# A change to a kernel

A Trainium2 kernel in raw Bass. Each change is traced through the code before it is run; then its result is given, and at the end why.

## The inputs

The reference program's inputs, by name, type and shape:

~~~text
x: float32 [16, 128, 256]
fside_S2_0: float32 [128]
ctx_2048: float32 [16, 128, 256]
L0_attn_W_Q: float32 [16, 256, 128]
L0_attn_b_Q: float32 [16, 128]
L0_attn_W_K: float32 [16, 256, 128]
L0_attn_b_K: float32 [16, 128]
L0_attn_W_V: float32 [16, 256, 128]
L0_attn_b_V: float32 [16, 128]
L0_attn_W_O: float32 [16, 128, 256]
L0_attn_b_O: float32 [256]
L0_xattn_k: float32 [16, 256]
L0_ffn_gate_w: float32 [16, 256]
L0_ffn_expert_gate_up: float32 [16, 352, 256]
L0_ffn_expert_down: float32 [16, 256, 176]
L0_ffn_shared_gate_up: float32 [1408, 256]
L0_ffn_shared_down: float32 [256, 704]
L0_ffn_shared_gate_vec: float32 [1, 256]
~~~

## The kernel

This version passes the check below. Parts that the changes do not touch are left out, as marked.

~~~python
import numpy as np
import concourse.bass as bass
from concourse import mybir
from contextlib import ExitStack
F32 = mybir.dt.float32
F32R = mybir.dt.float32r
ALU = mybir.AluOpType
ACT = mybir.ActivationFunctionType
AX = mybir.AxisListType
BATCH, SEQ, D = 16, 128, 256
HEADS, DH = 16, 128
PAIRS = HEADS // 2
GB = 4
GROUPS = BATCH // GB
GT = GB * SEQ
CH = D // 128
# ... lines 17 to 23 left out
HB = BATCH // 2
EXPERTS, TOPK, INTER, SHARED = 16, 4, 176, 704
IREST = INTER - 128
SBLK = 2 * SHARED // 128
SCH = (SHARED + 127) // 128
SLAST = SHARED - 128 * (SCH - 1)
LG = EXPERTS + 2
TOKENS = BATCH * SEQ
# ... lines 32 to 45 stand in the diff
        def bank(name):
            return ctx.enter_context(nc.psum_tensor(name, [128, 512], F32))
        def sem(name):
            return ctx.enter_context(nc.semaphore(name))
        banks = [bank(f"bank{i}") for i in range(8)]
        x = sb("x", [128, BATCH + 1, D])
        ident = sb("ident", [128, 128])
# ... lines 53 to 58 left out
        actx = ExitStack()
        xhat = sb("xhat", [128, GB, D], c=actx)
        xt_hi = sb("xt_hi", [128, CH, GT], F32R, actx)
        xt_lo = sb("xt_lo", [128, CH, GT], F32R, actx)
        raw = [sb(f"raw{i}", [128, PW], c=actx) for i in range(2)]
        w_hi = sb("w_hi", [128, PAIRS, CH, PW], F32R, actx)
        w_lo = sb("w_lo", [128, PAIRS, CH, PW], F32R, actx)
        wo = sb("wo", [128, HEADS, D], c=actx)
        bqk = sb("bqk", [128, PAIRS, 4], c=actx)
        bv = sb("bv", [128, HEADS], c=actx)
        bo = sb("bo", [128, D], c=actx)
        const = sb("const", [128, D], c=actx)
        trig = sb("trig", [128, 2, GB, SEQ], c=actx)
        mask = sb("mask", [128, SEQ], c=actx)
        turn_all = [sb(f"turn{m}", [128, 4, GT], c=actx) for m in range(2)]
        turn = [[t[:, i, :] for i in range(4)] for t in turn_all]
        rot = [[sb(f"rot{m}{h}", [128, GT], c=actx) for h in range(2)] for m in range(2)]
        v = [sb(f"v{i}", [128, GB, 2 * DH], c=actx) for i in range(2)]
        prob = [sb(f"prob{h}", [128, GB, SEQ], c=actx) for h in range(2)]
        prob_t = [sb(f"prob_t{h}", [128, GB, SEQ], c=actx) for h in range(2)]
        z_t = [sb(f"z_t{h}", [128, GB, SEQ], c=actx) for h in range(2)]
        negmax = sb("negmax", [128, 2, GB], c=actx)
        total = sb("total", [128, 2, GB], c=actx)
        rtotal = sb("rtotal", [128, 2, GB], c=actx)
        bv_wide = [*prob_t, *z_t]
        proj = banks[0:2]
        score = banks[2:4]
        pt_bank, zt_bank = banks[4], banks[5]
# ... lines 87 to 93 stand in the diff
        xn = sb("xn", [128, GB, D], c=bctx)
        vcs = sb("vcs", [128, GB, D], c=bctx)
        v_t = sb("v_t", [128, CH, BATCH, SEQ], c=bctx)
        c_t = sb("c_t", [128, CH, BATCH, SEQ], c=bctx)
        o_t = sb("o_t", [128, CH, BATCH, SEQ], c=bctx)
        toep = [sb(f"toep{i}", [128, D], c=bctx) for i in range(2)]
# ... lines 100 to 105 left out
        bctx.close()
        cctx = ExitStack()
        gue_hi = sb("gue_hi", [128, EXPERTS, CH, 2 * INTER], F32R, cctx)
        gus_hi = sb("gus_hi", [128, CH, SBLK * 128], F32R, cctx)
# ... lines 110 to 123 stand in the diff
        dctx = ExitStack()
        gue_raw = sb("gue_raw", [128, EXPERTS, CH, 2 * INTER], c=dctx)
        gus_raw = sb("gus_raw", [128, CH, SBLK * 128], c=dctx)
        dctx.close()
        gue_lo = sb("gue_lo", [128, EXPERTS, CH, 2 * INTER], F32R, ectx)
        gus_lo = sb("gus_lo", [128, CH, SBLK * 128], F32R, ectx)
        dctx = ExitStack()
        toep_all = sb("toep_all", [128, FILTERS, D], c=dctx)
        dctx.close()
        dne = sb("dne", [128, EXPERTS, 2, D], c=ectx)
        dns = sb("dns", [128, SCH, D], c=ectx)
        sctx = ExitStack()
        sg = [sb(f"sg{i}", [128, GT], c=sctx) for i in range(2)]
# ... lines 137 to 143 stand in the diff
        sctx.close()
        sb("shared_work", [128, 4 * GT], c=ectx)
        gate = sb("gate", [128, CH, LG], c=ectx)
# ... lines 147 to 158 stand in the diff
        topf = sb("topf", [128, GB, 8], c=ectx)
        hit = [sb(f"hit{i}", [128, GB, TOPK, EXPERTS], BF16, ectx) for i in range(2)]
        place = sb("place", [128, GB, TOPK, EXPERTS], c=ectx)
        chosen = sb("chosen", [128, GB, EXPERTS], BF16, ectx)
        run = sb("run", [128, BATCH + 1, EXPERTS], BF16, ectx)
        pos = sb("pos", [128, GB, EXPERTS], c=ectx)
        destf = sb("destf", [128, GB, TOPK], c=ectx)
        dest = sb("dest", [128, BATCH * TOPK], U32, ectx)
        expw = sb("expw", [128, BATCH, TOPK + 1], c=ectx)
        wsum = sb("wsum", [128, BATCH], c=ectx)
        weight = sb("weight", [128, BATCH, TOPK], c=ectx)
        share = sb("share", [128, BATCH], c=ectx)
        cnt = sb("cnt", [128, EXPERTS], c=ectx)
        ntile = sb("ntile", [128, EXPERTS], c=ectx)
        ends = sb("ends", [128, EXPERTS], c=ectx)
        before = sb("before", [128, EXPERTS], c=ectx)
        skipped = sb("skipped", [128, EXPERTS], c=ectx)
        slot = sb("slot", [128, 2], c=ectx)
        table = sb("table", [2, 128], I32, ectx)
        ectx.close()
# ... lines 179 to 246 left out
        zero_ready = sem("zero_ready")
        zero_filled = sem("zero_filled")
        xh_ready = sem("xh_ready")
# ... lines 250 to 268 left out
        slot_ready = sem("slot_ready")
        slot_turned = sem("slot_turned")
        table_ready = sem("table_ready")
# ... lines 272 to 277 left out
        et_ready = sem("et_ready")
# ... lines 279 to 285 left out
        ey_ready = sem("ey_ready")
        ey_taken = sem("ey_taken")
        comb_done = sem("comb_done")
# ... lines 289 to 295 stand in the diff
            for p in range(PAIRS):
                step(0, p, lambda k, p=p: p >= k, True)
            with eng.Fori(1, GROUPS) as g:
                for p in range(PAIRS):
# ... lines 300 to 303 left out
        def _(sp):
            sp.dma_start(x[:, 0:GB, :], x_in[:, 0:GB, :]).then_inc(x_in_sem[0], 16)
            sp.dma_start(ident[:], ident_in).then_inc(small_loaded, 16)
            n = 0
            for p in range(PAIRS):
# ... lines 309 to 314 left out
                if p == 0:
# ... lines 316 to 319 left out
                    sp.dma_start(bo[:], bo_in.partition_broadcast(128)).then_inc(small_loaded, 16)
                    for g in range(1, GROUPS):
                        sp.dma_start(x[:, g * GB:(g + 1) * GB, :],
# ... lines 323 to 328 stand in the diff
            sp.wait_ge(acc_taken, 2 * GROUPS)
            sp.dma_start(skip[:], skip_in).then_inc(skip_loaded, 16)
            sp.dma_start(same[:], same_in).then_inc(skip_loaded, 16)
            sp.dma_start(turned[:], turned_in).then_inc(conv_loaded, 16)
            sp.dma_start(toep_all[:], bass.AP(tensor=kpad_in.tensor, offset=kpad_in.offset + 1,
                                              ap=[[1, 128], [SEQ + D, FILTERS], [1, D]])).then_inc(conv_loaded, 16)
# ... lines 335 to 337 left out
            sp.wait_ge(zero_filled, 16 * (ROWS // FILL))
            sp.dma_start(gate[:], gate_in).then_inc(consts_loaded, 16)
            sp.dma_start(count[:], count_in).then_inc(consts_loaded, 16)
            sp.dma_start(route[:], route_in).then_inc(consts_loaded, 16)
# ... lines 342 to 350 left out
            for g in range(GROUPS):
                sp.wait_ge(scattered[g], 16 * GB * TOPK)
            sp.wait_ge(table_ready, 1)
            def slot_rows(s):
# ... lines 355 to 374 stand in the diff
        def halves(step, eng):
            step(0, 0, True)
            step(1, 1, True)
# ... lines 378 to 383 left out
        def _(pe):
# ... lines 385 to 395 left out
            def transpose_probs(s, h, live):
# ... lines 397 to 401 left out
                for b in range(GB):
                    last = nc.tensor.transpose(pt_bank[:, b * 128:(b + 1) * 128],
                                               prob[h][:, b, :], ident[:])
                last.then_inc(pt_ready, 1)
            def weigh_values(s, p, h, first):
                pe.wait_ge(pt_taken, s * 2 - 4 + h + 1)
                if not (first and p == 2 and h == 0):
# ... lines 409 to 414 left out
            def step(g, p, live, first):
                s = g * PAIRS + p
                if live(1):
                    q = (p - 1) % PAIRS
# ... lines 419 to 427 left out
                if p == 0 and live(0):
                    pe.wait_ge(xhat_ready, g * GB + GB)
                    for c in range(CH):
                        if not first and c == 0:
                            pe.wait_ge(qk_used, s * 4)
                        if not first and c == 1:
                            pe.wait_ge(v_taken, s * 2 - 1)
                        for b in range(GB):
                            last = nc.tensor.transpose(proj[c][:, b * 128:(b + 1) * 128],
                                                       xhat[:, b, c * 128:(c + 1) * 128], ident[:])
                        last.then_inc(xt_ready, 1)
                if live(3):
                    r = (p - 3) % PAIRS
                    pe.wait_ge(zt_taken, s * 2 - 4)
                    if r == 0:
                        if first:
# ... lines 444 to 446 left out
                    for b in range(GB):
                        for h in range(2):
                            last = nc.tensor.matmul(
                                acc[b // 2][:, (b % 2) * D:(b % 2 + 1) * D], z_t[h][:, b, :],
                                wo[:, 2 * r + h, :], start=(r == 0 and b % 2 == 0 and h == 0),
                                stop=(r == PAIRS - 1 and h == 1), skip_group_check=True)
                    last.then_inc(wo_done, 1)
                for h in range(2):
                    if live(2):
                        transpose_probs(s, h, live)
                        if h == 1:
                            weigh_values(s, p, 0, first)
# ... lines 459 to 469 left out
                if live(2):
                    weigh_values(s, p, 1, first)
                for i, col in enumerate((QE, QO, KE, KO)):
                    if live(0):
                        if first and i == 0:
# ... lines 475 to 561 left out
            def token_transpose(g):
                pe.wait_ge(xh_ready, GB * (g + 1))
# ... lines 564 to 584 left out
            def token_ranks(g):
# ... lines 586 to 590 left out
                nc.tensor.matmul(o, count[:, 0, :], chosen[:].rearrange("p b e -> p (b e)"),
                                 start=True, stop=False)
                last = nc.tensor.matmul(o, count[:, 1, :],
                                        run[:, GB * g:GB * (g + 1), :].rearrange("p b e -> p (b e)"),
                                        start=False, stop=True)
                if g == GROUPS - 1:
                    last = nc.tensor.matmul(banks[1][:, 128:128 + EXPERTS], count[:, 1, :], run[:, BATCH, :],
                                            start=False, stop=True, skip_group_check=True)
                last.then_inc(rank_ready, 1)
            def product3(o, parts, at=0):
                n = len(parts)
                for i, (lh, ll, rh, rl) in enumerate(parts):
                    nc.tensor.matmul(o, lh, rh, start=(i == 0 and at == 0), stop=False, skip_group_check=True)
                    nc.tensor.matmul(o, lh, rl, start=False, stop=False, skip_group_check=True)
                    last = nc.tensor.matmul(o, ll, rh, start=False, stop=(i == n - 1), skip_group_check=True)
# ... lines 606 to 624 left out
            def shared_down(g, i):
# ... lines 626 to 632 left out
                for b in range(GB):
                    last = nc.tensor.matmul(banks[6 + b // 2][:, (b % 2) * D:(b % 2 + 1) * D],
                                            hs[n % 2][lo:128, b * 128:(b + 1) * 128], dns[lo:128, i, :],
                                            start=(i == 0 and b % 2 == 0), stop=(i == SCH - 1), skip_group_check=True)
                last.then_inc(hm_used, 1)
            def slot_transpose(s):
                pe.wait_ge(xe_loaded[s % 4], 16 * (s // 4 + 1))
                if s >= 2:
                    pe.wait_ge(eh_lo_done, s - 1)
                for c in range(CH):
                    last = nc.tensor.transpose(banks[s % 2][:, c * 128:(c + 1) * 128],
                                               xe[s % 4][:, c * 128:(c + 1) * 128], ident[:])
                last.then_inc(et_ready, 1)
# ... lines 646 to 654 left out
            def slot_turn(s):
# ... lines 656 to 658 left out
                nc.tensor.transpose(banks[4 + s % 2][:, 0:128], eh[s % 2][:, 0:128], ident[:])
                nc.tensor.transpose(banks[4 + s % 2][0:IREST, 128:256], eh[s % 2][:, 128:INTER],
                                    ident[:]).then_inc(eht_ready, 1)
            def slot_down(s, e):
                pe.wait_ge(eht_taken, s + 1)
                if s >= 2:
                    pe.wait_ge(ey_taken, s - 1)
                o = banks[6 + s % 2][:, 0:D]
# ... lines 667 to 670 left out
            def slot_expert(s):
                return bass.ds(pe.value_load(table[0:1, s:s + 1], min_val=0, max_val=EXPERTS - 1), 1)
# ... lines 673 to 678 left out
            for g in range(GROUPS - 1):
# ... lines 680 to 688 left out
                        token_transpose(g + 1)
                        token_logits(g + 1)
                    if g and i == 3:
                        token_ranks(g + 1)
# ... lines 693 to 698 stand in the diff
            pe.wait_ge(acc_added, GB * (GROUPS - 1))
            pe.wait_ge(gue_hi_done, EXPERTS)
            pe.wait_ge(gue_lo_done, EXPERTS)
            slot_transpose(0)
            slot_transpose(1)
            experts = [slot_expert(0), None, None, None]
            for s in range(SLOTS + 2):
                if s < SLOTS:
                    slot_up(s, experts[s % 4])
                if s + 1 < SLOTS:
                    experts[(s + 1) % 4] = slot_expert(s + 1)
                if s + 2 < SLOTS:
# ... lines 711 to 713 left out
                if 1 <= s <= SLOTS:
                    slot_turn(s - 1)
            pe.wait_ge(ey_taken, SLOTS)
# ... lines 717 to 722 left out
        def _(act):
# ... lines 724 to 732 left out
            def step(g, p, live, first):
                s = g * PAIRS + p
# ... lines 735 to 741 left out
                if first and p == 1:
# ... lines 743 to 754 left out
                        act.wait_ge(xt_ready, g * 2 + c + 1)
                        nc.scalar.copy(xt_hi[:, c, :], proj[c][:]).then_inc(xt_hi_done, 1)
                if live(2):
                    exps(1)
# ... lines 759 to 769 stand in the diff
                        if i < 2:
                            act.wait_ge(pt_ready, s * 2 - 4 + h + 1)
                            if live(3):
                                act.wait_ge(zt_ready, s * 2 - 6 + h + 1)
# ... lines 774 to 780 left out
            nc.scalar.activation(warm[:], ident[:, 0:1], ACT.Sqrt)
# ... lines 782 to 802 left out
            def toep_step(f, i, first):
                if not first:
                    act.wait_ge(y_ready, f * 4 - 4)
                src = toep_all[:, i, :] if first else toep_all[:, bass.ds(f, 1), :].rearrange("p a n -> p (a n)")
# ... lines 807 to 832 left out
            nc.scalar.activation(warm[:], ident[:, 0:1], ACT.Sqrt)
# ... lines 834 to 853 left out
            def slot_high(s):
                act.wait_ge(et_ready, s + 1)
                if s >= 2:
                    act.wait_ge(eup_ready, s - 1)
                nc.scalar.copy(xe_hi[s % 2][:], banks[s % 2][:, 0:D].rearrange("p (c t) -> p c t", c=CH)).then_inc(eh_hi_done, 1)
# ... lines 859 to 872 left out
            for s in range(SLOTS + 1):
                if s < SLOTS:
                    slot_silu(s)
                if s + 2 < SLOTS:
                    slot_high(s + 2)
# ... lines 878 to 885 stand in the diff
        def _(pool):
            nc.gpsimd.memset(x[:, BATCH, :], 0.0)
            nc.gpsimd.memset(mv[:, BATCH, :], 0.0)
            nc.gpsimd.memset(rstd[:, BATCH:BATCH + 1], 0.0).then_inc(spare_set, 1)
            nc.gpsimd.memset(zeros[:], 0.0).then_inc(zero_ready, 1)
            pool.wait_ge(small_loaded, SMALL)
            for i in range(4):
                nc.gpsimd.tensor_copy(bv_wide[i][:],
                                      bv[:, 4 * i:4 * i + 4].unsqueeze(2).to_broadcast([128, 4, 128])).then_inc(bv_spread, 1)
            pool.wait_ge(bv_spread, 4)
            def step(g, p, live, first):
                s = g * PAIRS + p
                for m in range(2):
# ... lines 899 to 903 left out
                    if m == 1 and live(1):
                        pool.wait_ge(rtotal_ready, s * 2 - 1)
                        nc.gpsimd.tensor_tensor(prob[0][:], prob[0][:],
                                                rtotal[:, 0, :].unsqueeze(2).to_broadcast([128, GB, SEQ]),
                                                ALU.mult).then_inc(prob_ready[0], 1)
                        pool.wait_ge(prob_ready[0], s)
                if p == 5 and live(0):
                    pool.wait_ge(const_ready, 1)
                    pool.wait_ge(xhat_ready, g * GB + GB)
                    xg = x[:, 0:GB, :] if first else x[:, bass.ds(g * GB, GB), :]
                    nc.gpsimd.tensor_tensor(xg, xg, const[:].unsqueeze(1).to_broadcast([128, GB, D]),
                                            ALU.add).then_inc(const_added, 1)
                    pool.wait_ge(const_added, g + 1)
            def pool_rot(m, s):
# ... lines 918 to 920 left out
                nc.gpsimd.tensor_tensor(rot[m][1][64:128, :], turn[m][1][64:128, :], turn[m][2][64:128, :],
                                        ALU.add).then_inc(rot_pool, 1)
                pool.wait_ge(rot_pool, s * 4 + 2 * m + 2)
            attention(step, pool)
            with pool.Fori(0, GROUPS // 2) as n:
                for i in range(2):
                    for j in range(2):
                        g = n * 2 + i
                        pool.wait_ge(skip_taken, g * 2 + j + 1)
                        xs = x[:, bass.ds(g * GB + 2 * j, 2), :]
                        nc.gpsimd.tensor_tensor(xs, xs, skip_term(i, j), ALU.add).then_inc(skip_added, 1)
            pool.wait_ge(vt_taken, 2 * GROUPS)
            pool.wait_ge(ct_taken, 2 * GROUPS)
            def kv_step(f, i, first):
                for half in range(2):
                    u = f * 2 + half
                    if not (first and i == 0):
                        pool.wait_ge(y_ready, u * 2 - 2)
                    ch = slice(i * RANKS, (i + 1) * RANKS) if first else bass.ds(f * RANKS, RANKS)
                    bs = slice(half * HB, (half + 1) * HB)
                    for c in range(CH):
                        nc.gpsimd.tensor_tensor(
                            kv[half][c][:],
                            v_t[:, c, bs, ch].unsqueeze(3).to_broadcast([128, HB, RANKS, RANKS]),
                            c_t[:, c, bs, ch].unsqueeze(2).to_broadcast([128, HB, RANKS, RANKS]),
                            ALU.mult).then_inc(kv_ready, 1)
            pool.wait_ge(skip_added, 2 * GROUPS)
            halves(kv_step, pool)
            pool.wait_ge(zero_filled, 16 * (ROWS // FILL))
            for g in range(GROUPS):
                pool.wait_ge(dest_ready, g + 1)
                for b in range(GB):
                    for k in range(TOPK):
                        n = (g * GB + b) * TOPK + k
# ... lines 955 to 973 stand in the diff
            def token_stats(k, lo, hi, early=0):
                done = counts[0]
                for b in range(max(lo, early), hi):
# ... lines 977 to 986 left out
                nc.vector.tensor_scalar(v, mv[:, lo:hi, 1], EPS, None, ALU.add).then_inc(var_ready, 1)
# ... lines 988 to 990 left out
                nc.vector.tensor_tensor(n, r, r, ALU.mult).then_inc(newton_done, 1)
                dve.wait_ge(newton_done, 4 * k + 1)
                nc.vector.tensor_tensor(n, n, v, ALU.mult).then_inc(newton_done, 1)
                dve.wait_ge(newton_done, 4 * k + 2)
                nc.vector.tensor_scalar(n, n, -0.5, 1.5, ALU.mult, ALU.add).then_inc(newton_done, 1)
                dve.wait_ge(newton_done, 4 * k + 3)
                nc.vector.tensor_tensor(r, r, n, ALU.mult).then_inc(newton_done, 1)
                dve.wait_ge(newton_done, 4 * k + 4)
            def normalise(dst, b, done):
                nc.vector.tensor_scalar(dst, x[:, bass.ds(b, 1), :].rearrange("p a n -> p (a n)"),
                                        mv[:, bass.ds(b, 1), 0:1].rearrange("p a n -> p (a n)"),
                                        rstd[:, bass.ds(b, 1)], ALU.subtract, ALU.mult).then_inc(done, 1)
# ... lines 1003 to 1008 left out
            def step(g, p, live, first):
                s = g * PAIRS + p
                if p == 0 and live(0):
# ... lines 1012 to 1015 left out
                    if first:
                        split_lo(0)
                        split_lo(1)
                if first and p == 1:
# ... lines 1020 to 1024 left out
                if first and p < PAIRS - 1:
                    split_lo(2 * p + 2)
                    split_lo(2 * p + 3)
                if p == PAIRS - 1 and live(0):
                    dve.wait_ge(xt_ready, g * 2 + 2)
                    ahead = (g + 1) % GROUPS
                    for b in range(GB):
                        normalise(xhat[:, b, :], ahead * GB + b, xhat_ready)
                for m in range(2):
                    t = turn[m]
                    if live(0):
                        for i in range(2):
# ... lines 1037 to 1040 left out
                            last = nc.vector.scalar_tensor_tensor(
                                turn_all[m][:, 2 * i:2 * i + 2, :], qk_bank[2 * m + i][:].unsqueeze(1).to_broadcast([128, 2, GT]),
                                bqk[:, p, 2 * m + i:2 * m + i + 1],
                                trig[:].rearrange("p a b t -> p a (b t)"), ALU.add, ALU.mult)
                            last.then_inc(qk_used, 1)
                if live(1):
                    for h in range(2):
                        dve.wait_ge(s_ready, s * 2 - 2 + h + 1)
                        nc.vector.scalar_tensor_tensor(
                            prob[h][:], score[h][:].rearrange("p (b t) -> p b t", b=GB), SCALE,
                            mask[:].unsqueeze(1).to_broadcast([128, GB, SEQ]), ALU.mult, ALU.add).then_inc(s_taken, 1)
                        dve.wait_ge(s_taken, s * 2 - 2 + h + 1)
                        nc.vector.tensor_reduce(negmax[:, h, :], prob[h][:], AX.X, ALU.max, negate=True).then_inc(max_ready, 1)
                if p == 2 and live(3):
                    for i in range(2):
                        dve.wait_ge(wo_done, g * PAIRS)
                        dve.wait_ge(const_added, g)
                        xs = x[:, bass.ds(g * GB - GB + 2 * i, 2), :]
                        nc.vector.tensor_tensor(xs, acc[i][:].rearrange("p (b n) -> p b n", b=2), xs,
                                                ALU.add).then_inc(acc_taken, 1)
# ... lines 1061 to 1063 left out
                for m in range(2):
# ... lines 1065 to 1073 left out
                    if live(0):
                        nc.vector.tensor_tensor(rot[m][0][64:128, :], t[1][0:64, :], t[2][0:64, :],
                                                ALU.add).then_inc(rot_dve, 1)
                if live(1):
                    totals(1)
                    dve.wait_ge(rtotal_ready, s * 2)
                    nc.vector.tensor_tensor(prob[1][:], prob[1][:],
                                            rtotal[:, 1, :].unsqueeze(2).to_broadcast([128, GB, SEQ]),
                                            ALU.mult).then_inc(prob_ready[1], 1)
                if first and p == 1:
                    dve.wait_ge(const_summed, 1)
                    nc.vector.tensor_tensor(const[:], acc[0][:, 0:D], bo[:], ALU.add).then_inc(const_ready, 1)
            for b in range(GB):
                normalise(xhat[:, b, :], b, xhat_ready)
# ... lines 1088 to 1091 left out
            for b in range(GB):
                normalise(xn[:, b, :], b, xn_ready)
            for g in range(GROUPS):
# ... lines 1095 to 1098 left out
                nc.vector.scalar_tensor_tensor(vcs[:], xn[:], skip[:], ctxg[g % 2][:], ALU.mult, ALU.mult).then_inc(vcs_ready, 1)
                if g < GROUPS - 1:
                    dve.wait_ge(vt_ready, g * 2 + 2)
                    dve.wait_ge(vcs_ready, g + 1)
                    for b in range(GB):
                        normalise(xn[:, b, :], (g + 1) * GB + b, xn_ready)
                for j in range(2):
# ... lines 1106 to 1108 left out
                    nc.vector.tensor_tensor(skip_term(g % 2, j), banks[4 + j][:].rearrange("p (b n) -> p b n", b=2),
                                            ctxg[g % 2][:, 2 * j:2 * j + 2, :], ALU.mult).then_inc(skip_taken, 1)
            def z_step(f, i, first):
                for half in range(2):
                    u = f * 2 + half
                    ch = slice(i * RANKS, (i + 1) * RANKS) if first else bass.ds(f * RANKS, RANKS)
                    bs = slice(half * HB, (half + 1) * HB)
                    for c in range(CH):
                        dve.wait_ge(y_ready, u * 2 + c + 1)
                        if not (first and i == 0 and half == 0):
                            dve.wait_ge(o_ready, u * 2 - 2 + c + 1)
                        nc.vector.tensor_tensor(
                            zc[c][:], banks[2 * half + c][:].rearrange("p (b i j) -> p b i j", b=HB, i=RANKS),
                            c_t[:, c, bs, ch].unsqueeze(3).to_broadcast([128, HB, RANKS, RANKS]),
                            ALU.mult).then_inc(y_taken, 1)
                    for c in range(CH):
                        dve.wait_ge(y_taken, u * 2 + c + 1)
                        nc.vector.tensor_reduce(o_t[:, c, bs, ch], zc[c][:].rearrange("p b i j -> p b j i"),
                                                AX.X, ALU.add).then_inc(o_ready, 1)
            halves(z_step, dve)
            dve.wait_ge(skip_added, 2 * GROUPS)
            for j in range(BATCH // 2):
                dve.wait_ge(back_ready, j + 1)
                xs = x[:, 2 * j:2 * j + 2, :]
                nc.vector.tensor_tensor(xs, banks[4 + j % 4][:].rearrange("p (b n) -> p b n", b=2), xs,
                                        ALU.add).then_inc(back_added, 1)
# ... lines 1135 to 1146 left out
            def route_choose(g):
                bs = slice(g * GB, (g + 1) * GB)
                dve.wait_ge(logit_ready, g + 1)
                nc.vector.tensor_copy(logit[:, bs, :], banks[0][:, 0:GB * LG].rearrange("p (b e) -> p b e", b=GB)).then_inc(logit_taken, 1)
                dve.wait_ge(logit_taken, g + 1)
                for b in range(g * GB, (g + 1) * GB):
                    last = nc.vector.max(top[:, b, :], logit[:, b, 0:EXPERTS])
                stepped(last)
                for b in range(GB):
# ... lines 1156 to 1161 stand in the diff
                    topf[:, :, 0:TOPK].unsqueeze(3).to_broadcast([128, GB, TOPK, EXPERTS]), ALU.is_equal))
                if g:
                    dve.wait_ge(rank_ready, g)
                with nc.allow_low_precision(reason="sums of four flags, of which one at most is set"):
                    stepped(nc.vector.tensor_reduce(chosen[:], h[:].rearrange("p b k e -> p b e k"), AX.X, ALU.add))
                for b in range(GB):
                    at = g * GB + b
                    last = nc.vector.tensor_tensor(run[:, at + 1, :], run[:, at, :], chosen[:, b, :], ALU.add)
# ... lines 1170 to 1173 left out
            def route_shift(n):
                half = slice(n * BATCH // 2, (n + 1) * BATCH // 2)
                nc.vector.tensor_tensor(expw[:, half, 0:TOPK], top[:, half, 0:TOPK],
                                        top[:, half, 0:1].to_broadcast([128, BATCH // 2, TOPK]), ALU.subtract)
                nc.vector.tensor_scalar(expw[:, half, TOPK], logit[:, half, EXPERTS], -1.0, None, ALU.mult).then_inc(shifted, 1)
            def route_weights(n):
                half = slice(n * BATCH // 2, (n + 1) * BATCH // 2)
                dve.wait_ge(exp_ready, n + 1)
                nc.vector.tensor_reduce(wsum[:, half], expw[:, half, 0:TOPK], AX.X, ALU.add)
                nc.vector.tensor_scalar(share[:, half], expw[:, half, TOPK], 1.0, None, ALU.add).then_inc(weight_step, 1)
# ... lines 1184 to 1187 left out
                nc.vector.tensor_tensor(weight[:, half, :], expw[:, half, 0:TOPK],
                                        wsum[:, half].unsqueeze(2).to_broadcast([128, BATCH // 2, TOPK]), ALU.mult).then_inc(weight_step, 1)
                dve.wait_ge(weight_step, 3 * n + 3)
            def route_place(g):
                dve.wait_ge(rank_ready, g + 1)
                nc.vector.tensor_tensor(pos[:], banks[1][:, 0:GB * EXPERTS].rearrange("p (b e) -> p b e", b=GB),
                                        ebase.unsqueeze(1).to_broadcast([128, GB, EXPERTS]), ALU.add).then_inc(rank_taken, 1)
                dve.wait_ge(rank_taken, g + 1)
                stepped(nc.vector.tensor_tensor(place[:], hit[g % 2][:], pos[:].unsqueeze(2).to_broadcast([128, GB, TOPK, EXPERTS]),
                                                ALU.mult))
                stepped(nc.vector.tensor_reduce(destf[:], place[:], AX.X, ALU.add))
                nc.vector.tensor_copy(dest[:, g * GB * TOPK:(g + 1) * GB * TOPK],
                                      destf[:].rearrange("p b k -> p (b k)")).then_inc(dest_ready, 1)
                dve.wait_ge(dest_ready, g + 1)
            def slot_table():
# ... lines 1203 to 1205 left out
                stepped(nc.vector.tensor_tensor(m, cnt[:].unsqueeze(2).to_broadcast(wide),
                                                tiles128.unsqueeze(1).to_broadcast(wide), ALU.is_gt))
                stepped(nc.vector.tensor_reduce(ntile[:], m, AX.X, ALU.add))
                stepped(nc.vector.tensor_tensor(m, iota.unsqueeze(1).to_broadcast(wide), iota.unsqueeze(2).to_broadcast(wide), ALU.is_le))
                stepped(nc.vector.tensor_tensor(m, m, ntile[:].unsqueeze(1).to_broadcast(wide), ALU.mult))
                stepped(nc.vector.tensor_reduce(ends[:], m, AX.X, ALU.add))
                nc.vector.tensor_scalar(skipped[:], ntile[:], -128.0, float(TOKENS), ALU.mult, ALU.add)
                stepped(nc.vector.tensor_scalar(before[:], ends[:], slot_n, None, ALU.is_le))
                stepped(nc.vector.tensor_tensor(skipped[:], skipped[:], before[:], ALU.mult))
                nc.vector.tensor_reduce(slot[:, 0:1], before[:], AX.X, ALU.add)
# ... lines 1216 to 1224 stand in the diff
                if n > 1:
                    dve.wait_ge(hm_used, n - 1)
                if i < SCH - 1:
                    dve.wait_ge(upb_ready, g * (SCH - 1) + i + 1)
                    nc.vector.tensor_tensor(hs[n % 2][:], banks[4 + i % 2][:], sg[n % 2][:], ALU.mult).then_inc(hm_done, 1)
                else:
                    h = slice(128 - SLAST, 128)
                    nc.vector.tensor_tensor(hs[n % 2][h, :], banks[2 + i % 2][h, :], sg[n % 2][h, :], ALU.mult).then_inc(hm_done, 1)
            def shared_add(g):
                dve.wait_ge(hm_used, SCH * (g + 1))
                for b in range(GB):
                    t = g * GB + b
                    nc.vector.scalar_tensor_tensor(x[:, t, :], banks[6 + b // 2][:, (b % 2) * D:(b % 2 + 1) * D],
                                                   share[:, t:t + 1], x[:, t, :], ALU.mult, ALU.add).then_inc(acc_added, 1)
            def tokens_normal(g):
                if g > 1:
# ... lines 1241 to 1247 stand in the diff
            dve.wait_ge(zero_filled, 16 * (ROWS // FILL))
            nc.vector.memset(run[:, 0, :], 0.0).then_inc(run_zero, 1)
            dve.wait_ge(back_added, BATCH // 2)
            token_stats(3, 0, 2 * GB)
# ... lines 1252 to 1292 left out
            def slot_low(s):
# ... lines 1294 to 1296 left out
                nc.vector.tensor_tensor(xe_lo[s % 2][:], banks[s % 2][:, 0:D].rearrange("p (c t) -> p c t", c=CH),
                                        xe_hi[s % 2][:].bitcast(F32), ALU.subtract).then_inc(eh_lo_done, 1)
            def slot_mult(s):
                dve.wait_ge(es_done, s + 1)
                if s >= 2:
                    dve.wait_ge(eht_ready, s - 1)
# ... lines 1303 to 1328 stand in the diff
            for i in range(SCH):
                shared_mult(GROUPS - 1, i)
                combine(i)
# ... lines 1332 to 1335 left out
_INS = ["x", "wqkv", "bqk", "bv", "wo", "bo", "trig", "mask", "ident", "ctx", "skip", "kpad", "same", "turned", "gate",
        "gue", "gus", "down", "downs", "count", "route"]
def layouts(x, fside_S2_0, ctx_2048, L0_attn_W_Q, L0_attn_b_Q, L0_attn_W_K, L0_attn_b_K, L0_attn_W_V, L0_attn_b_V,
            L0_attn_W_O, L0_attn_b_O, L0_xattn_k, L0_ffn_gate_w, L0_ffn_expert_gate_up, L0_ffn_expert_down,
            L0_ffn_shared_gate_up, L0_ffn_shared_down, L0_ffn_shared_gate_vec):
    a = np.asarray
    def qk(w):
        return a(w).reshape(PAIRS, 2, CH, 128, 64, 2).transpose(0, 2, 3, 5, 1, 4).reshape(PAIRS, CH, 128, 256)
    wv = a(L0_attn_W_V).reshape(PAIRS, 2, CH, 128, DH).transpose(0, 2, 3, 1, 4).reshape(PAIRS, CH, 128, 256)
    wqkv = np.concatenate([qk(L0_attn_W_Q), qk(L0_attn_W_K), wv], axis=3)
    def bias(b):
        return a(b).reshape(PAIRS, 2, 64, 2).transpose(1, 2, 0, 3).reshape(128, PAIRS, 2)
    freqs = np.outer(np.arange(SEQ, dtype=np.float32),
                     (1.0 / np.float32(10000.0) ** (np.arange(0, DH, 2, dtype=np.float32) / DH)).astype(np.float32))
    gate = np.zeros((LG, D), np.float32)
    gate[:EXPERTS], gate[EXPERTS] = a(L0_ffn_gate_w), a(L0_ffn_shared_gate_vec)[0]
    sgu, full = a(L0_ffn_shared_gate_up), 128 * (SCH - 1)
    gus = np.concatenate([sgu[:full], sgu[SHARED:SHARED + full], sgu[full:SHARED], sgu[SHARED + full:]])
    dwn = a(L0_ffn_expert_down).transpose(2, 0, 1)
    down = np.zeros((128, EXPERTS, 2, D), np.float32)
    down[:, :, 0], down[:IREST, :, 1] = dwn[:128], dwn[128:]
    sdn = a(L0_ffn_shared_down).T
    downs = np.zeros((128, SCH, D), np.float32)
# ... lines 1359 to 1365 stand in the diff
        "wqkv": wqkv,
        "bqk": np.concatenate([bias(L0_attn_b_Q), bias(L0_attn_b_K)], axis=2),
        "bv": a(L0_attn_b_V).T,
        "wo": a(L0_attn_W_O).transpose(1, 0, 2),
        "bo": a(L0_attn_b_O),
        "trig": np.tile(np.stack([np.cos(freqs).T, np.sin(freqs).T], 1)[:, :, None, :], (2, 1, GB, 1)).astype(np.float32),
        "mask": np.where(np.tril(np.ones((SEQ, SEQ), bool)), 0.0, MASKED).astype(np.float32),
        "ident": np.eye(128, dtype=np.float32),
        "ctx": a(ctx_2048).transpose(1, 0, 2),
        "skip": a(fside_S2_0).reshape(SEQ, 1),
        "kpad": np.pad(a(L0_xattn_k), ((0, 0), (SEQ, 0))),
        "turned": np.eye(128, dtype=np.float32)[::-1],
        "same": np.kron(np.eye(FILTERS), np.ones((RANKS, RANKS))).astype(np.float32),
        "gate": gate.reshape(LG, CH, 128).transpose(2, 1, 0),
        "gue": a(L0_ffn_expert_gate_up).reshape(EXPERTS, 2 * INTER, CH, 128).transpose(3, 0, 2, 1),
        "gus": gus.reshape(SBLK * 128, CH, 128).transpose(2, 1, 0),
        "down": down,
        "downs": downs,
        "count": count.astype(mybir.dt.np(BF16)),
        "route": route.astype(np.float32),
    }
def kernel(**inputs):
# ... lines 1388 to 1392 left out
    for name in _INS:
        array = np.ascontiguousarray(laid_out[name])
        arrays[f"in_{name}"] = array
        args.append(nc.dram_tensor(f"in_{name}", array.shape, mybir.dt.from_np(array.dtype), kind="ExternalInput").ap())
    out = nc.dram_tensor("out", (SEQ, BATCH, D), F32, kind="ExternalOutput").ap()
# ... lines 1398 to 1400 left out
~~~

## The check

Each version is built for the chip and then run in the instruction-level simulator with its race detector on. The run must end, and the outputs must be finite and agree with the reference within bounds. A version can fail by a data race, a semaphore race, a deadlock, NaN or inf, wrong values, a read of memory that it has not written, or a refusal by the build. The simulator fills memory that was never written with NaN and refuses most reads of bytes that still belong to an earlier tile.

## Change 1, to the kernel above

~~~diff
--- before.py
+++ after.py
@@ -32,14 +32,19 @@
 SLOTS = (TOKENS * TOPK + EXPERTS * 127) // 128
 FILL = 7 * 4 * 128
 ROWS = -(-(EXPERTS * TOKENS + SLOTS * 128) // FILL) * FILL
-LOW_BYTES = 80 * 1024
+XW = D + 2 * TOPK
+FAR = 100000.0
+YBUFS = 3
+PICKS = TOKENS * TOPK + 1
+LOW_BYTES = 81152
 U32 = mybir.dt.uint32
 I32 = mybir.dt.int32
 BF16 = mybir.dt.bfloat16
 def decoder(nc, x_in, wqkv_in, bqk_in, bv_in, wo_in, bo_in, trig_in, mask_in, ident_in,
             ctx_in, skip_in, kpad_in, same_in, turned_in, gate_in, gue_in, gus_in, down_in, downs_in,
             count_in, route_in, out):
-    rows_dram = nc.dram_tensor("xs", (ROWS, D), F32, kind="Internal").ap()
+    rows_dram = nc.dram_tensor("xs", (ROWS, XW), F32, kind="Internal").ap()
+    picks_dram = nc.dram_tensor("picks", (PICKS + YBUFS * 128, D), F32, kind="Internal").ap()
     with ExitStack() as ctx:
         def sb(name, shape, dt=F32, c=ctx):
             return c.enter_context(nc.sbuf_tensor(name, shape, dt))
@@ -87,7 +92,7 @@
         qk_bank = [proj[0], proj[1], pt_bank, proj[0]]
         v_bank = [proj[1], pt_bank]
         acc = banks[6:8]
-        zeros = sb("zeros", [128, 4, D], c=actx)
+        zeros = sb("zeros", [128, 4, XW], c=actx)
         actx.close()
         bctx = ExitStack()
         ctxg = [sb(f"ctxg{i}", [128, GB, D], c=bctx) for i in range(2)]
@@ -110,14 +115,16 @@
         th = [sb(f"th{i}", [128, CH, GT], F32R, cctx) for i in range(2)]
         tl = [sb(f"tl{i}", [128, CH, GT], F32R, cctx) for i in range(2)]
         xctx = ExitStack()
-        xh = [sb(f"xh{i}", [128, GB, D], c=xctx) for i in range(2)]
+        xh = [sb(f"xh{i}", [128, GB, XW], c=xctx) for i in range(2)]
         xctx.close()
         xctx = ExitStack()
-        xe = [sb(f"xe{i}", [128, D], c=xctx) for i in range(4)]
+        xe = [sb(f"xe{i}", [128, XW], c=xctx) for i in range(4)]
         xe_hi = [sb(f"xe_hi{i}", [128, CH, 128], F32R, xctx) for i in range(2)]
         xe_lo = [sb(f"xe_lo{i}", [128, CH, 128], F32R, xctx) for i in range(2)]
         xctx.close()
-        yk = [sb(f"yk{i}", [128, D], c=cctx) for i in range(8)]
+        cctx.close()
+        cctx = ExitStack()
+        yk = [sb(f"yk{i}", [128, TOPK, D], c=cctx) for i in range(8)]
         cctx.close()
         ectx = ExitStack()
         sb("below", [128, LOW_BYTES // 4], c=ectx)
@@ -137,7 +144,7 @@
         hs = [sb(f"hs{i}", [128, GT], c=sctx) for i in range(2)]
         sctx.close()
         sctx = ExitStack()
-        ysb = [sb(f"ysb{i}", [128, D], c=sctx) for i in range(3)]
+        ysb = [sb(f"ysb{i}", [128, D], c=sctx) for i in range(YBUFS)]
         esilu = [sb(f"esilu{i}", [128, INTER], c=sctx) for i in range(2)]
         eh = [sb(f"eh{i}", [128, INTER], c=sctx) for i in range(2)]
         eht = [sb(f"eht{i}", [128, 2, 128], c=sctx) for i in range(2)]
@@ -147,12 +154,20 @@
         gate_hi = sb("gate_hi", [128, CH, LG], F32R, ectx)
         gate_lo = sb("gate_lo", [128, CH, LG], F32R, ectx)
         count = sb("count", [128, 2, 128], BF16, ectx)
-        route = sb("route", [128, 3 * EXPERTS + 2], c=ectx)
+        route = sb("route", [128, 3 * EXPERTS + 2 + BATCH * TOPK + YBUFS], c=ectx)
         iota = route[:, 0:EXPERTS]
         ebase = route[:, EXPERTS:2 * EXPERTS]
         tiles128 = route[:, 2 * EXPERTS:3 * EXPERTS]
         slot_n = route[:, 3 * EXPERTS:3 * EXPERTS + 1]
         slot_row = route[:, 3 * EXPERTS + 1:3 * EXPERTS + 2]
+        at = 3 * EXPERTS + 2
+        pick_id = route[:, at:at + BATCH * TOPK].rearrange("p (b k) -> p b k", b=BATCH)
+        spare_id = route[:, at + BATCH * TOPK:at + BATCH * TOPK + YBUFS]
+        diag = sb("diag", [128, 128], BF16, ectx)
+        slot_e = sb("slot_e", [128, 128], c=ectx)
+        match = sb("match", [128, TOPK], c=ectx)
+        found = sb("found", [128, 1], c=ectx)
+        pick_at = sb("pick_at", [128, SLOTS], U32, ectx)
         logit = sb("logit", [128, BATCH, LG], c=ectx)
         top = sb("top", [128, BATCH, 8], c=ectx)
         topi = sb("topi", [128, GB, 8], U32, ectx)
@@ -289,7 +304,8 @@
         stored = sem("stored")
         scattered = [sem(f"scattered{g}") for g in range(GROUPS)]
         xe_loaded = [sem(f"xe_loaded{i}") for i in range(4)]
-        y_stored = [sem(f"y_stored{i}") for i in range(3)]
+        y_stored = [sem(f"y_stored{i}") for i in range(YBUFS)]
+        diag_ready, spread, spread_taken, matched, id_ready = [sem(n) for n in ("diag_ready", "spread", "spread_taken", "matched", "id_ready")]
         yk_loaded = [sem(f"yk_loaded{i}") for i in range(8)]
         block = ctx.enter_context(nc.Block())
         def attention(step, eng):
@@ -323,6 +339,10 @@
                                      x_in[:, g * GB:(g + 1) * GB, :]).then_inc(x_in_sem[g], 16)
                 if p == 0:
                     sp.dma_start(wo[:], wo_in).then_inc(wo_loaded, 16)
+            sp.wait_ge(zero_ready, 1)
+            for n in range(ROWS // FILL):
+                rows = rows_dram[n * FILL:(n + 1) * FILL, :].rearrange("(n p r) d -> p n r d", p=128, r=4)
+                sp.dma_start(rows, zeros[:].unsqueeze(1).to_broadcast([128, FILL // 512, 4, XW])).then_inc(zero_filled, 16)
             sp.wait_ge(v_ready, 2 * PAIRS * GROUPS)
             for g in range(2):
                 sp.dma_start(ctxg[g][:], ctx_in[:, g * GB:(g + 1) * GB, :]).then_inc(ctx_loaded[g], 16)
@@ -355,20 +375,25 @@
                 return bass.ds(sp.value_load(table[1:2, s:s + 1], min_val=0, max_val=ROWS - 128), 128)
             def slot_load(s):
                 sp.dma_start(xe[s % 4][:], rows_dram[slot_rows(s), :]).then_inc(xe_loaded[s % 4], 16)
-            def slot_store(s):
-                sp.wait_ge(ey_taken, s + 1)
-                sp.dma_start(rows_dram[slot_rows(s), :], ysb[s % 3][:]).then_inc(y_stored[s % 3], 16)
             for s in range(4):
                 slot_load(s)
-            for s in range(SLOTS + 5):
-                if s + 4 < SLOTS:
-                    sp.wait_ge(et_ready, s + 1)
-                    slot_load(s + 4)
-                if s >= 5:
-                    slot_store(s - 5)
+            for s in range(SLOTS - 4):
+                sp.wait_ge(et_ready, s + 1)
+                sp.wait_ge(id_ready, s + 1)
+                slot_load(s + 4)
+            for i in range(YBUFS):
+                sp.wait_ge(y_stored[i], 16 * ((SLOTS - i + YBUFS - 1) // YBUFS))
+            def pick_load(b):
+                rows = picks_dram[1 + b * 128 * TOPK:1 + (b + 1) * 128 * TOPK, :]
+                sp.dma_start(yk[b % 8][:], rows.rearrange("(p k) d -> p k d", k=TOPK)).then_inc(yk_loaded[b % 8], 16)
+            for b in range(8):
+                pick_load(b)
             for j in range(BATCH // 2):
                 sp.wait_ge(comb_done, 2 * TOPK * (j + 1))
                 sp.dma_start(out[:, 2 * j:2 * j + 2, :], x[:, 2 * j:2 * j + 2, :]).then_inc(stored, 16)
+                if j < 4:
+                    pick_load(2 * j + 8)
+                    pick_load(2 * j + 9)
             sp.wait_ge(stored, 16 * BATCH // 2)
         def skip_term(i, j):
             return dc[i][j][:].rearrange("p b i j -> p (b i j)").rearrange("p (b l) -> p b l", b=2)
@@ -693,6 +718,9 @@
                 if g == GROUPS - 2:
                     pe.wait_ge(slot_ready, 1)
                     nc.tensor.transpose(banks[1][0:2, 256:384], slot[:], ident[:]).then_inc(slot_turned, 1)
+                    pe.wait_ge(diag_ready, 1)
+                    nc.tensor.matmul(banks[1][:, 384:512], count[:, 1, :], diag[:], start=True, stop=True,
+                                     skip_group_check=True).then_inc(spread, 1)
                 shared_down(g, SCH - 1)
             pe.wait_ge(table_ready, 1)
             pe.wait_ge(sg_done, SCH * (GROUPS - 1))
@@ -759,11 +787,6 @@
                 if first and p < PAIRS - 1:
                     split_hi(2 * p + 2)
                     split_hi(2 * p + 3)
-                if first and p == PAIRS - 1:
-                    act.wait_ge(zero_ready, 1)
-                    for n in range(ROWS // FILL):
-                        rows = rows_dram[n * FILL:(n + 1) * FILL, :].rearrange("(n p r) d -> p n r d", p=128, r=4)
-                        act.dma_start(rows, zeros[:].unsqueeze(1).to_broadcast([128, FILL // 512, 4, D])).then_inc(zero_filled, 16)
                 if live(2):
                     for i in range(4):
                         h = i % 2
@@ -878,8 +901,8 @@
                 if s >= 1:
                     slot_turned_take(s - 1)
             act.wait_ge(ey_taken, SLOTS)
-            for i in range(3):
-                act.wait_ge(y_stored[i], 16 * ((SLOTS - i + 2) // 3))
+            for i in range(YBUFS):
+                act.wait_ge(y_stored[i], 16 * ((SLOTS - i + YBUFS - 1) // YBUFS))
             for i in range(SCH):
                 shared_silu(GROUPS - 1, i)
         @block.gpsimd
@@ -955,19 +978,12 @@
                         nc.gpsimd.indirect_dma_start(
                             rows_dram, bass.IndirectOffsetOnAxis(ap=dest[:, n:n + 1], axis=0), xh[g % 2][:, b, :], None
                         ).then_inc(scattered[g], 16)
-            for i in range(3):
-                pool.wait_ge(y_stored[i], 16 * ((SLOTS - i + 2) // 3))
-            n = 0
-            for j in range(BATCH // 2):
-                for k in range(TOPK):
-                    for b in (2 * j, 2 * j + 1):
-                        if n >= 8:
-                            pool.wait_ge(comb_done, n - 7)
-                        at = b * TOPK + k
-                        nc.gpsimd.indirect_dma_start(
-                            yk[n % 8][:], None, rows_dram, bass.IndirectOffsetOnAxis(ap=dest[:, at:at + 1], axis=0)
-                        ).then_inc(yk_loaded[n % 8], 16)
-                        n += 1
+            for s in range(SLOTS):
+                pool.wait_ge(id_ready, s + 1)
+                pool.wait_ge(ey_taken, s + 1)
+                nc.gpsimd.indirect_dma_start(
+                    picks_dram, bass.IndirectOffsetOnAxis(ap=pick_at[:, s:s + 1], axis=0), ysb[s % YBUFS][:], None
+                ).then_inc(y_stored[s % YBUFS], 16)
         @block.vector
         def _(dve):
             counts = [0]
@@ -1156,6 +1172,8 @@
                     last = nc.vector.max_index(topi[:, b, :], top[:, g * GB + b, :], logit[:, g * GB + b, 0:EXPERTS])
                 stepped(last)
                 stepped(nc.vector.tensor_copy(topf[:], topi[:]))
+                nc.vector.tensor_copy(xh[g % 2][:, :, D:D + TOPK], topf[:, :, 0:TOPK])
+                nc.vector.tensor_copy(xh[g % 2][:, :, D + TOPK:XW], pick_id[:, bs, :])
                 h = hit[g % 2]
                 stepped(nc.vector.tensor_tensor(
                     h[:], iota.unsqueeze(1).unsqueeze(1).to_broadcast([128, GB, TOPK, EXPERTS]),
@@ -1216,9 +1234,13 @@
                 stepped(nc.vector.tensor_reduce(slot[:, 1:2], skipped[:], AX.X, ALU.add))
                 nc.vector.tensor_scalar(slot[:, 0:1], slot[:, 0:1], float(EXPERTS - 1), None, ALU.min)
                 nc.vector.tensor_scalar(slot[:, 1:2], slot[:, 1:2], slot_row, None, ALU.add).then_inc(slot_ready, 1)
+                dve.wait_ge(slot_ready, 1)
+                nc.vector.tensor_scalar(diag[:], ident[:], slot[:, 0:1], None, ALU.mult).then_inc(diag_ready, 1)
             def slot_table_take():
                 dve.wait_ge(slot_turned, 1)
+                dve.wait_ge(spread, 1)
                 nc.vector.tensor_copy(table[:], banks[1][0:2, 256:384]).then_inc(table_ready, 1)
+                nc.vector.tensor_copy(slot_e[:], banks[1][:, 384:512]).then_inc(spread_taken, 1)
             def shared_mult(g, i):
                 n = g * SCH + i
                 dve.wait_ge(sg_done, n + 1)
@@ -1241,7 +1263,7 @@
                     dve.wait_ge(scattered[g - 2], 16 * GB * TOPK)
                     dve.wait_ge(tt_ready, CH * (g - 1))
                 for b in range(GB):
-                    normalise(xh[g % 2][:, b, :], g * GB + b, xh_ready)
+                    normalise(xh[g % 2][:, b, 0:D], g * GB + b, xh_ready)
             def expert_low(e):
                 dve.wait_ge(gue_hi_done, e + 1)
                 nc.vector.tensor_tensor(gue_lo[:, e], gue_raw[:, e], gue_hi[:, e].bitcast(F32), ALU.subtract).then_inc(gue_lo_done, 1)
@@ -1303,26 +1325,40 @@
                 nc.vector.tensor_tensor(eh[s % 2][:], banks[2 + s % 2][:, INTER:2 * INTER], esilu[s % 2][:], ALU.mult).then_inc(eh_done, 1)
             def slot_out(s):
                 dve.wait_ge(ey_ready, s + 1)
-                if s >= 3:
-                    dve.wait_ge(y_stored[s % 3], 16 * (s // 3))
-                nc.vector.tensor_copy(ysb[s % 3][:], banks[6 + s % 2][:, 0:D]).then_inc(ey_taken, 1)
+                if s >= YBUFS:
+                    dve.wait_ge(y_stored[s % YBUFS], 16 * (s // YBUFS))
+                nc.vector.tensor_copy(ysb[s % YBUFS][:], banks[6 + s % 2][:, 0:D]).then_inc(ey_taken, 1)
+            def slot_ids(s):
+                dve.wait_ge(xe_loaded[s % 4], 16 * (s // 4 + 1))
+                nc.vector.scalar_tensor_tensor(match[:], xe[s % 4][:, D:D + TOPK], slot_e[:, s:s + 1],
+                                               xe[s % 4][:, D + TOPK:XW], ALU.is_equal, ALU.mult).then_inc(matched, 1)
+                dve.wait_ge(matched, 2 * s + 1)
+                nc.vector.tensor_reduce(found[:], match[:], AX.X, ALU.add).then_inc(matched, 1)
+                dve.wait_ge(matched, 2 * s + 2)
+                nc.vector.tensor_scalar(pick_at[:, s:s + 1], found[:], FAR, spare_id[:, s % YBUFS:s % YBUFS + 1],
+                                        ALU.add, ALU.min).then_inc(id_ready, 1)
+            dve.wait_ge(spread_taken, 1)
             slot_low(0)
+            slot_ids(0)
             slot_low(1)
+            slot_ids(1)
             for s in range(SLOTS + 2):
                 if s < SLOTS:
                     slot_mult(s)
                 if s + 2 < SLOTS:
                     slot_low(s + 2)
+                    slot_ids(s + 2)
                 if s >= 2:
                     slot_out(s - 2)
             n = [0]
             def combine(j):
                 for k in range(TOPK):
                     for b in (2 * j, 2 * j + 1):
-                        dve.wait_ge(yk_loaded[n[0] % 8], 16 * (n[0] // 8 + 1))
-                        if k:
+                        if k == 0:
+                            dve.wait_ge(yk_loaded[b % 8], 16 * (b // 8 + 1))
+                        else:
                             dve.wait_ge(comb_done, n[0] - 1)
-                        nc.vector.scalar_tensor_tensor(x[:, b, :], yk[n[0] % 8][:], weight[:, b, k:k + 1], x[:, b, :],
+                        nc.vector.scalar_tensor_tensor(x[:, b, :], yk[b % 8][:, k, :], weight[:, b, k:k + 1], x[:, b, :],
                                                        ALU.mult, ALU.add).then_inc(comb_done, 1)
                         n[0] += 1
             dve.wait_ge(acc_added, GB * (GROUPS - 1))
@@ -1359,7 +1395,9 @@
     downs[:, :SCH - 1] = sdn[:full].reshape(SCH - 1, 128, D).transpose(1, 0, 2)
     downs[128 - SLAST:, SCH - 1] = sdn[full:]
     e, n = np.arange(EXPERTS), np.arange(128)[:, None]
-    route = np.concatenate([np.tile(np.concatenate([e, TOKENS * e, 128 * e]), (128, 1)), n, 128 * n], 1)
+    ids = 1 + (n[:, :, None] * TOPK + 128 * TOPK * np.arange(BATCH)[:, None] + np.arange(TOPK)).reshape(128, -1) - int(FAR)
+    spare = PICKS + n + 128 * np.arange(YBUFS)
+    route = np.concatenate([np.tile(np.concatenate([e, TOKENS * e, 128 * e]), (128, 1)), n, 128 * n, ids, spare], 1)
     count = np.stack([np.triu(np.ones((128, 128)), 1), np.ones((128, 128))], 1)
     return {
         "x": a(x).transpose(1, 0, 2),
~~~

### Trace

1. Hunks in order.
- Constants: XW = 264, FAR, YBUFS = 3, PICKS = 8193, LOW_BYTES 81920 → 81152; new DRAM `picks`, `xs` widened.
- `zeros`, `xh`, `xe` widened; `yk` moves to a fresh context at the base, as 8 × [4, 256].
- `route` gains 67 columns; `diag`, `slot_e`, `match`, `found`, `pick_at` are new; five semaphores are new.
- SP takes the zero fill from ACT, loses `slot_store`, gains `pick_load`.
- PE adds a matmul into banks[1] columns 384:512.
- Pool replaces 64 gathers with 79 scatters.
- DVE tags `xh`, makes `diag`, copies `slot_e`, adds `slot_ids`, changes `combine`.
- Host builds ids and spares.

2. Is the low region still large enough? gue_hi is 16·2·352·4 = 45056 bytes, gus_hi 2·1408·4 = 11264, th and tl 16384 together, and xh 2·4·264·4 = 8448. The sum is 81152, exactly LOW_BYTES. The xe group is 4·1056 + 4·1024 = 8320, below 8448. The printed bctx tensors give 67584; lines 100 to 105 are left out, so the bctx total cannot be formed. Kv (8192), zc (4096), `same` and `turned` (512 each) would bring it to about 80900 if `dc` is a view, still under 81152.

3. Does the upper region fit? The fixed ectx part is 81152 + 45056 + 11264 + 32768 + 6144 + 8192 = 184576. The small tensors are: gates 432, count 512, route 468, diag 256, slot_e 512, match 16, found 4, pick_at 316, logit 1152, top/topi/topf 768, hit 1024, place 1024, chosen 128, run 544, pos 256, destf 64, dest 256, expw 320, wsum/weight/share 384, five of 64 = 320, slot 8, table 512. They sum to 9276, so ectx is 193852. With x 17408 and ident 512 the total is 211772, against about 212992. The unseen lines 53 to 58 and padding share about 1,200 bytes. Net growth is 1372 − 768 = 604. The total cannot be closed on the printed lines; it stays a small risk, and nothing printed exceeds the limit.

4. Zero fill. `sp.wait_ge(zero_ready, 1)` follows the pool memset of `zeros`. ROWS is 12·3584 = 43008, so 12 DMAs raise zero_filled to 192 = `16 * (ROWS // FILL)`, the value SP, DVE and pool wait on. `zeros` starts near offset 185120, among ectx's small tensors; gate, count and route load after `sp.wait_ge(zero_filled, ...)`, and DVE waits for it too. Removing the ACT issue removes only ACT's zero_ready wait.

5. Are the tag columns of `xh` written before the scatter, and not too early? `route_choose(g)` waits `logit_ready`, which needs PE's transposes of `xh`, hence `tokens_normal(g)`, which waits `scattered[g - 2]`. `topf` is read after `stepped`. Both copies precede dest_ready g+1 on DVE, a strict FIFO by the Trainium skill's PSUM page, with later `stepped` waits between. Pool scatters after dest_ready. All 264 columns are then written, and the PE reads only columns 0:256.

6. Expert per slot. `diag` is ident times slot column 0, values 0 to 15, exact in bf16. It follows `dve.wait_ge(slot_ready, 1)`. The ones matrix `count[:, 1, :]` gives out[m, n] = slot[n], so slot_e[:, s] holds slot s's expert on all partitions. Does `start=True` harm the bank's other data? The Trainium skill's PSUM page says it clears bits over the bank, not data; the rank groups are finished, and the transposed slots stay readable. DVE reads only after both `slot_turned` and `spread`. PE waits diag_ready, issued with no dependence on PE after slot_ready, so no cycle forms.

7. Is banks[1] rewritten while `slot_e` is copied? `table_ready` is raised one instruction before the copy, and PE waits `table_ready`, not `spread_taken`, before `slot_transpose(1)`. PE also waits `acc_added` 12 and `gue_lo_done` 16, both DVE increments. If either final increment stands after `slot_table_take` on DVE, FIFO order closes it. `shared_add(2)` needs hm_used 18, hence `shared_down(2, 5)`, issued by PE after the spread matmul. The call order on DVE lies in left-out lines 1252 to 1292. This remains the least certain ordering, not an established race.

8. Slot ids. A live row of expert e has one matching k, giving found = 1 + id − 100000; adding FAR gives 1 to 8192, below the spare. A zero row has found = 0, giving 100000, so min takes the spare, also for expert 0 where 0 matches but multiplies id 0. Slots past the total read the zero tail from row 32768. All integers are below 2^24. Spares are 8193 to 8576; picks has 8193 + 384 = 8577 rows, so indices are in bounds. Host ids are 512b + 4p + k, width 50 + 64 + 3 = 117, matching `route`.

9. `slot_ids` reuse: `match` is rewritten after matched 2s + 2. `found` is rewritten at s+1 after waiting matched 2s + 3, an instruction behind the reader of slot s on the FIFO. `pick_at[:, s]` is a fresh column. Operands are SBUF fp32 starting at partition 0.

10. Loads. `slot_load(s + 4)` waits both et_ready and id_ready s + 1, the two readers of xe[s % 4]. At s = 0 it refills xe[0]; the last is s = 74, loading 78. DVE's ids(s+2) needs slot s+2, which needs id_ready s − 1, already issued. No cycle.

11. Scatters. Pool waits id_ready and ey_taken s + 1. `slot_out(3)` waits y_stored[0] ≥ 16, so ysb and spare set 0 are free before scatter 3; slot 78 uses set 0 with a wait of 16·26. Final counts for 79 slots are 27, 26, 26 stores, matching (79 − i + 2)//3. Each token and k lands once, so all rows 1 to 8192 are written before SP's `pick_load`.

12. `yk` covers 32768 bytes of gue_hi. SP's y_stored wait chains through ey_taken to ey_ready of slot 78, behind `slot_up(78)` on PE. The last shared group uses gus_hi, th and tl from 45056 up. `pick_load(8)` follows comb_done 8, which ends tokens 0 and 1; yk_loaded reaches 32 as `combine` expects.

13. Ranking: no definite fault appears. Residual risks are the banks[1] copy against `slot_transpose(1)`, and the tight space. The riskiest new access is `yk` over gue_hi, closed by `sp.wait_ge(y_stored[i], ...)`. The forecast is a pass.

Verdict before the run: it passes the check (chance of passing: 77 in 100).

### Result

The version passed the check. It also gave the right result on a Trainium2 chip.

## Why change 1 passed

A near version failed with a data race:

~~~text
PsumBankConflict: PSUM bank conflict (core 0): DVE READ(bank1) and the earlier PE WRITE(bank1) both use PSUM bank 1, partitions 0-31, and nothing orders them: the earlier instruction is PE instruction #3221 and engine DVE is only synchronized with PE instructions through #3220.
Prior Instruction I-4004 :  PE Matmult wait:S[diag_ready]>=1 out=[dt.float32@bank1_set+384:[[512, 128], [1, 128]]] in=[dt.bfloat16@diag_set:[[128, 128], [1, 128]], dt.bfloat16@count_set+128:[[256, 128], [1, 128]]] start_tensor_calc=True stop_tensor_calc=True tile_size=(128, 128) tile_position=(0, 0)  update:S[spread]++1
[cut]
~~~

From that version to this one:

~~~diff
--- before.py
+++ after.py
@@ -1239,6 +1239,6 @@
             def slot_table_take():
                 dve.wait_ge(slot_turned, 1)
+                dve.wait_ge(spread, 1)
                 nc.vector.tensor_copy(table[:], banks[1][0:2, 256:384]).then_inc(table_ready, 1)
-                dve.wait_ge(spread, 1)
                 nc.vector.tensor_copy(slot_e[:], banks[1][:, 384:512]).then_inc(spread_taken, 1)
             def shared_mult(g, i):
~~~

The easiest place to break was bank 1. The change adds a PE matmul that writes `banks[1][:, 384:512]` directly after the transpose that writes `banks[1][0:2, 256:384]`, and DVE then reads both column ranges. The Trainium skill's PSUM page gives the rule: two engines on one bank and quadrant must be kept apart by bank, not by address.

In `slot_table_take` both `dve.wait_ge(slot_turned, 1)` and `dve.wait_ge(spread, 1)` stand before the first copy, so DVE touches the bank only after both PE writes have completed.

In the near version `dve.wait_ge(spread, 1)` stood after the `table` copy. `slot_turned` is raised by the transpose, so DVE was synchronized with PE only through #3220, while the matmul that carries `update:S[spread]++1` is #3221. The message names that matmul as the earlier write and a DVE read of bank 1. The reader is likely the `table` copy, since the `slot_e` copy already came after the wait. Columns 256:384 and 384:512 are disjoint, but the bank is the same.

The other new paths close too: `slot_load` waits for `et_ready` and `id_ready`, and `pick_load` starts only after all `y_stored` counts.

The trace in hindsight. The forecast was right. Step 6 decided it: "DVE reads only after both `slot_turned` and `spread`", though it did not name the bank conflict that this prevents.

One remark in step 9 is too wide: the output `pick_at` is U32, not fp32, though nothing rests on it. Recounted: 81152 for the low region, 9276 for the small tensors, 211772 on the printed lines, 117 route columns, 8577 rows of picks, 79 slots with 27, 26 and 26 stores.

Step 3 rested on left-out lines 53 to 58, and step 2 on lines 100 to 105; the pass settles that the build finds space for step 3 and, for the simulator, that no overlap from step 2 does harm; it does not give the bctx total. Step 7 rested on lines 1252 to 1292; the pass settles, for the simulator, that the `slot_e` copy is ordered before PE's next write to bank 1.

To carry over. When a PE write is added to a PSUM bank and quadrant that another engine already reads, check that the reader's first access there that is not already ordered before the new write waits for it too, even where the columns are disjoint.
